# A change to a kernel

A Trainium2 kernel in Tile. Each change is traced through the code before it is run; then its result is given, and at the end why.

## The inputs

The reference program's inputs, by name, type and shape:

~~~text
x: float32 [4, 512, 512]
ctx_2048: float32 [4, 64, 512]
itok_Sx4_0_63: int32 [512, 4]
g_xattn: float32 [2]
g_ffn: float32 [2]
L0_xattn_desc_router: float32 [64, 512]
L0_xattn_W_q: float32 [512, 512]
L0_xattn_b_q: float32 [512]
L0_ffn_gate_w: float32 [32, 512]
L0_ffn_bias: float32 [32]
L0_ffn_w_gate: float32 [32, 256, 512]
L0_ffn_w_up: float32 [32, 256, 512]
L0_ffn_w_down: float32 [32, 512, 256]
L0_ffn_sg: float32 [256, 512]
L0_ffn_su: float32 [256, 512]
L0_ffn_sd: float32 [512, 256]
L1_ffn_router_w: float32 [8, 512]
L1_ffn_gate_w: float32 [8, 512, 352]
L1_ffn_up_w: float32 [8, 512, 352]
L1_ffn_down_w: float32 [8, 352, 512]
L1_ffn_s_gate_w: float32 [512, 704]
L1_ffn_s_gate_b: float32 [704]
L1_ffn_s_up_w: float32 [512, 704]
L1_ffn_s_up_b: float32 [704]
L1_ffn_s_down_w: float32 [704, 512]
L1_ffn_s_down_b: float32 [512]
~~~

## The kernel

This version passes the check below. Parts that the changes do not touch are left out, as marked.

~~~python
import math
from contextlib import ExitStack
import concourse.bass as bass
import concourse.tile as tile
from concourse import mybir
from concourse._compat import with_exitstack
from concourse.masks import make_identity
F32 = mybir.dt.float32
I32 = mybir.dt.int32
AF = mybir.ActivationFunctionType
ALU = mybir.AluOpType
AX = mybir.AxisListType
PSUM = bass.MemoryType.PSUM
DRAM = bass.MemoryType.DRAM
P = 128
B, S, D = 4, 512, 512
T = B * S
NT = T // P
TB = S // P
DC = D // P
N = 64
KSET = 4
HEADS = 16
HD = D // HEADS
E0, K0, I0, CAP = 32, 6, 256, 192
SCALE0 = 1.5
# ... lines 27 to 45 stand in the diff
f2 h0 t0 j t0*2 f2 m2 h0 m2 t0*2 m2*3 n1 h1 e0 h1*2 g0*2 h1*3 t1 r0 t1*2 h1*2 e0*2 t1 e0 t1*2 r0 e0 r0 t1*2
# ... lines 47 to 55 stand in the diff
PLACE = {t: (g, j) for g, ts in enumerate(GROUPS) for j, t in enumerate(ts)}
EPS = 1e-5
BIG = 3.0e38
SENT = -3.3e38
HIT = 3.3e38
EXP = [1.000000032258689, 0.4999999419164143, 0.16666430800008777, 0.041668004726484326,
       0.008374195651311374, 0.0013843606757282282]
# ... lines 63 to 73 left out
):
    nc = tc.nc
    V, A, G, PE = nc.vector, nc.scalar, nc.gpsimd, nc.tensor
    const = ctx.enter_context(tc.tile_pool(name="const", bufs=1))
    dram = ctx.enter_context(tc.tile_pool(name="dram", bufs=1, space=DRAM))
    sm = ctx.enter_context(tc.tile_pool(name="sm", bufs=2))
    work = ctx.enter_context(tc.tile_pool(name="work", bufs=2))
# ... lines 81 to 87 stand in the diff
    y4_dram = dram.tile([2 * T, D], F32, name="y4_dram")
    xs = [const.tile([P, D], F32, name=f"x{t}") for t in range(NT)]
    lnT = [const.tile([P, DC, S], F32, name=f"lnT{g}") for g in range(B)]
    descT_sb = const.tile([P, DC, N], F32, name="descT_sb")
    nc.sync.dma_start(out=descT_sb, in_=descT)
    wq_sb = []
    for ec in range(DC):
        wq = work.tile([P, D], F32, name=f"wq{ec}", tag="row", bufs=NROW)
        nc.sync.dma_start(out=wq, in_=w_q[ec * P : (ec + 1) * P, :])
        wq_sb.append(wq)
# ... lines 98 to 109 left out
    for g in range(B):
        if g % 2 == 0:
            for h in range(2):
                nc.sync.dma_start(out=lnT[g + h], in_=xT[g + h])
        for t in GROUPS[g]:
            nc.sync.dma_start(out=xs[t], in_=x[t * P : (t + 1) * P, :])
# ... lines 116 to 128 left out
    G.affine_select(
        out=tri, in_=ones, compare_op=ALU.is_gt, fill=0.0, base=0,
        pattern=[[1, P]], channel_multiplier=-1,
# ... lines 132 to 134 left out
    tokid = const.tile([P, NT], I32, name="tokid")
    G.iota(tokid, pattern=[[P, NT]], base=0, channel_multiplier=1)
    tok1 = const.tile([P, NT], F32, name="tok1")
    G.tensor_scalar(tok1, tokid, 1.0, None, ALU.add)
    scope12 = ExitStack()
    sm12 = scope12.enter_context(tc.tile_pool(name="sm12", bufs=1))
    tri1 = sm12.tile([P, P], F32, name="tri1")
    G.tensor_tensor(tri1, tri, ident, ALU.add)
    ident2 = sm12.tile([P, N], F32, name="ident2")
    G.tensor_tensor(ident2, ident[:, :N], ident[:, N:], ALU.add)
    iota_i = sm12.tile([P, N], I32, name="iota_i")
    G.iota(iota_i, pattern=[[1, N]], base=0, channel_multiplier=0)
    iota_f = sm12.tile([P, N], F32, name="iota_f")
# ... lines 148 to 158 stand in the diff
    G.memset(odd[:, :, 2], 1.0)
    expert_i = sm12.tile([P, NQ, 3], I32, name="expert_i")
    G.iota(expert_i, pattern=[[2, NQ], [0, 3]], base=0, channel_multiplier=0)
    expert = const.tile([P, NQ, 3], F32, name="expert")
    G.tensor_copy(expert, expert_i)
    G.tensor_tensor(expert, expert, odd, ALU.add)
# ... lines 165 to 176 stand in the diff
    flat0 = wall.rearrange("p w n -> p (w n)")
    wbuf0 = [flat0[:, w * W0 : (w + 1) * W0] for w in range(NW0)]
    def rsqrt_near(y, w, a):
        q = w[1]
        V.tensor_scalar(y.bitcast(I32), a.bitcast(I32), -0.5, 1597463007.0, ALU.mult, ALU.add)
        V.tensor_tensor(w[0], y, y, ALU.mult)
        V.tensor_tensor(w[0], w[0], a, ALU.mult)
# ... lines 184 to 195 left out
    def exp_parts(e, c, m, q):
# ... lines 197 to 199 left out
        V.tensor_scalar(m, m, magic, None, ALU.subtract)
# ... lines 201 to 211 left out
    def transposed(dst, src, name, part=slice(0, P)):
# ... lines 213 to 225 left out
    before = ExitStack()
    ENG = mybir.EngineType
    before.enter_context(tc.manual_schedule(engines={ENG.PE, ENG.DVE, ENG.Activation}))
    inv_sqrt_d = 1.0 / math.sqrt(D)
    NP = 2 * TB
    def tiles2(p):
        return [GROUPS[2 * p + a][k] for k in range(B) for a in range(2)]
    zero = work.tile([P, D], F32, name="zero", tag="row", bufs=NROW)
    G.memset(zero, 0.0)
# ... lines 235 to 241 stand in the diff
    itok_f = sm12.tile([P, TB, KSET], F32, name="itok_f")
    V.tensor_copy(itok_f, itok_sb)
    mask, bm = chain[:, 0, :].rearrange("p (g n) -> p g n", n=N), sm12.tile([P, TB, N], F32, name="bm")
    hit = chain[:, 1:5, :].rearrange("p a n -> p (a n)").rearrange("p (k g n) -> p k g n", k=KSET, n=N)
    for k in range(KSET):
        G.tensor_tensor(
            hit[:, k], iota_f[:, None, :].to_broadcast([P, TB, N]),
            itok_f[:, :, k : k + 1].to_broadcast([P, TB, N]), ALU.subtract,
# ... lines 250 to 253 left out
    V.tensor_scalar(bm, mask, 1.0, BIG, ALU.subtract, ALU.mult)
# ... lines 255 to 266 left out
    msum = sm12.tile([P, 1], F32, name="msum")
    mrow = work.tile([P, D], F32, name="mrow", tag="sg")
    A.activation(mrow, pm, AF.Identity, accum_out=msum)
    V.tensor_scalar(msum, msum, -1.0 / D, None, ALU.mult)
    V.tensor_scalar(mrow, mrow, msum, None, ALU.add)
    bq_desc = sm12.tile([1, N], F32, name="bq_desc")
# ... lines 273 to 277 left out
    mT = sm12.tile([P, DC, N], F32, name="mT")
    A.copy(mT, pmt[:, :DC, :])
    V.scalar_tensor_tensor(
        mask, pmt[:, None, DC, :].to_broadcast([P, TB, N]), inv_sqrt_d, mask, ALU.mult, ALU.mult
    )
    V.tensor_tensor(bm, bm, mask, ALU.add)
    s1 = sm12.tile([P, NP, N + 6], F32, name="s1")
    G.memset(s1[:, :, N:], SENT)
    v1, rep1 = [sm12.tile([P, NP, 8], F32, name=n) for n in ("v1", "rep1")]
    G.memset(rep1, SENT)
    PARTS = [[0], [1], [2, 3]]
# ... lines 289 to 291 left out
    def look1(u):
        n = len(tiles1(u))
        s6 = sm12.tile([P, n, 6], F32, name=f"s61_{u}", tag=f"s61_{u}")
        mv = stats1[u] = sm12.tile([P, n, 2], F32, name=f"mv1_{u}", tag=f"mv1_{u}")
        for j, t in enumerate(tiles1(u)):
            V.bn_stats(s6[:, j, :], xs[t])
            V.bn_aggr(mv[:, j, :], s6[:, j, :])
            yield
    def score1(p):
        pss = ps.tile([P, S], F32, name=f"pss{p}", tag="g")
        for c in range(DC):
            for a in range(2):
                PE.matmul(
                    pss[a * N : (a + 1) * N, :], lhsT=mT[:, c, :], rhs=lnT[2 * p + a][:, c, :],
# ... lines 306 to 308 left out
        sT = work.tile([P, S], F32, name=f"sT{p}", tag="sg")
# ... lines 310 to 314 left out
    def pick1(u):
        na = len(PARTS[u])
        n = B * na
        a = sm12.tile([P, 3, n], F32, name=f"a1_{u}", tag="a1", bufs=2)
# ... lines 319 to 324 left out
        p, a0 = divmod(PARTS[u][0], 2)
        V.tensor_tensor(
            sv, scores1[p].rearrange("p k (a n) -> p a k n", n=N)[:, a0 : a0 + na],
            rs.rearrange("p (a k) -> p a k", a=na)[:, :, :, None].to_broadcast([P, na, B, N]), ALU.mult,
        )
        g = PARTS[u][0]
        V.tensor_tensor(sv, sv, bm[:, g : g + na, None, :].to_broadcast([P, na, B, N]), ALU.add)
# ... lines 332 to 334 left out
        V.tensor_tensor(d, v[:, :, 1], v[:, :, 0], ALU.subtract)
# ... lines 336 to 341 left out
        wa = wa1[u] = sm12.tile([P, n, N], F32, name=f"wa{u}", tag=f"wa{n}")
        V.tensor_tensor(wa, s[:, :, :N], v[:, :, 0:1].to_broadcast([P, n, N]), ALU.is_equal)
        V.tensor_tensor(wa, wa, r[:, :, None].to_broadcast([P, n, N]), ALU.max)
# ... lines 345 to 347 left out
    norms2 = [sm12.tile([P, 5, NP], F32, name=f"n2_{p}") for p in range(2)]
    def mix1(u):
        na = len(PARTS[u])
        p, off = divmod(PARTS[u][0], 2)
# ... lines 352 to 357 left out
        wT = work.tile([P, 2, 2, P], F32, name=f"wT{u}", tag="xnT", bufs=3)
        A.copy(wT[:, :na], pw)
        yield
        def sums(kk, a):
            for r in range(2):
# ... lines 363 to 366 left out
                h = slice(r * N, (r + 1) * N)
                PE.matmul(po, lhsT=wT[h, a, kk, :], rhs=ctx_sb[h, kk, :], start=True, stop=True)
                V.scalar_tensor_tensor(
                    xs[t], po, gates1[u][:, j : j + 1], xs[t], ALU.mult, ALU.add, accum_out=a5[:, 4, i : i + 1]
# ... lines 371 to 373 left out
        def squares(i):
            t = tiles2(p)[i]
            sq = work.tile([P, S], F32, name=f"sq{t}", tag="sg")
            A.activation(sq, xs[t], AF.Square, bias=a5[:, 0, i : i + 1], accum_out=a5[:, 1, i : i + 1])
        for h in range(na):
# ... lines 379 to 382 left out
            means(slice(some[0], some[-1] + 1, some[1] - some[0]))
# ... lines 384 to 386 left out
    def cols(t):
        g, j = PLACE[t]
        return lnT[g][:, :, j * P : (j + 1) * P]
    def norm2(p):
        nm, ss, va, nb, _ = [norms2[p][:, j, :] for j in range(5)]
# ... lines 392 to 397 left out
    def rows2_(p):
        rs, nb = norms2[p]
        for j, t in enumerate(tiles2(p)):
            h = hs[t] = work.tile([P, D], F32, name=f"h{t}", tag="row", bufs=NROW)
            if p == 0:
                A.activation(h, xs[t], AF.Identity, bias=nb[:, j : j + 1], scale=rs[:, j : j + 1])
            else:
                V.tensor_scalar(h, xs[t], rs[:, j : j + 1], nb[:, j : j + 1], ALU.mult, ALU.add)
            nc.sync.dma_start(out=h_dram[t * P : (t + 1) * P, :D], in_=h)
            yield
    def turn2(p):
        for t in tiles2(p):
            transposed(cols(t), hs.pop(t), f"pth{t}")
            yield
    lgs = {}
    def logits2(p):
        pl = ps.tile([P, S], F32, name=f"pl{p}", tag="u")
        for c in range(DC):
            for a in range(2):
                PE.matmul(
                    pl[a * E0 : (a + 1) * E0, :], lhsT=gate0_sb[:, c, :], rhs=lnT[2 * p + a][:, c, :],
# ... lines 419 to 421 left out
        lT = work.tile([P, S], F32, name=f"lT{p}", tag="sg")
# ... lines 423 to 426 left out
        lgs[p] = sm12.tile([P, NP * E0], F32, name=f"lg{p}", tag="lg", bufs=2)
        A.copy(lgs[p], plt.rearrange("p k e -> p (k e)"))
        yield
    s2 = sm12.tile([P, NP, E0 + 2], F32, name="s2")
    G.memset(s2[:, :, E0:], SENT)
    v2, rep2 = [sm12.tile([P, NP, 8], F32, name=n) for n in ("v2", "rep2")]
    G.memset(rep2, SENT)
    sel2 = sm12.tile([P, B, TB, E0], F32, name="sel2")
    rows2 = sm12.tile([P, B, TB, E0], F32, name="rows2")
    G.memset(rows2[:, :, 0, :], 0.0)
    def gate2(p):
        lg, (w, u, z, c, m, q, _) = lgs[p], [chain[:, j, :] for j in range(7)]
# ... lines 439 to 458 left out
        V.tensor_tensor(s2[:, :, :E0], sc, bias0_sb[:, None, :].to_broadcast([P, NP, E0]), ALU.add)
        mr = flat[:, 3 * NP * E0 :][:, : NP * (E0 + 2)].rearrange("p (j e) -> p j e", e=E0 + 2)
        top_picks(s2, K0, E0, v2, rep2, mr)
        sel = sel2[:, :, 2 * p : 2 * p + 2, :]
        V.tensor_scalar(
            sel, mr.rearrange("p (k a) e -> p k a e", a=2)[:, :, :, :E0], HIT, None, ALU.is_equal
        )
        if p == 0:
            V.tensor_copy(rows2[:, :, 1, :], sel2[:, :, 0, :])
            V.tensor_tensor(rows2[:, :, 2, :], sel2[:, :, 0, :], sel2[:, :, 1, :], ALU.add)
        else:
            V.tensor_tensor(rows2[:, :, 3, :], rows2[:, :, 2, :], sel2[:, :, 2, :], ALU.add)
        yield
        sc4 = sc.rearrange("p (k a) e -> p k a e", a=2)
        V.tensor_tensor(sc4, sc4, sel, ALU.mult)
        r = sm12.tile([P, NP], F32, name=f"r2_{p}", tag="r2")
        V.tensor_reduce(r, sc, AX.X, ALU.add)
        V.reciprocal(r, r)
        V.tensor_scalar(r, r, SCALE0, gf[:, 0:1], ALU.mult, ALU.mult)
        wts = sm12.tile([P, B, 2, E0], F32, name=f"wts{p}", tag="wts")
        V.tensor_tensor(
            wts.rearrange("p k a e -> p (k a) e"), sc, r[:, :, None].to_broadcast([P, NP, E0]), ALU.mult
# ... lines 481 to 485 left out
    def load_w0(w, wgu_d, wd_d):
        wgu = wbuf0[w % NW0][:, : 2 * DC * I0].rearrange("p (c i) -> p c i", c=DC)
        wd = wbuf0[w % NW0][:, 2 * DC * I0 :].rearrange("p (c d) -> p c d", d=D)
# ... lines 489 to 496 left out
    def shared0(g, wgu, wd, early):
        it = work.tile([P, I0 // P, S], F32, name=f"it0s_{g}", tag="it")
        for ic in range(I0 // P):
            pg = ps.tile([P, S], F32, name=f"pg0s_{g}_{ic}", tag="g")
            pu = ps.tile([P, S], F32, name=f"pu0s_{g}_{ic}", tag="u")
            for i0, p_ in ((0, pg), (I0, pu)):
                for c in range(DC):
                    PE.matmul(
                        p_, lhsT=wgu[:, c, i0 + ic * P : i0 + (ic + 1) * P], rhs=lnT[g][:, c, :],
# ... lines 506 to 508 left out
            sg = work.tile([P, 512], F32, name=f"sg0s_{g}_{ic}", tag="sg")
# ... lines 510 to 518 left out
        for j, t in enumerate(GROUPS[g]):
            po = ps.tile([P, D], F32, name=f"po0s_{t}", tag="o")
            if early:
                PE.matmul(po, lhsT=ident, rhs=xs[t], start=True, stop=False)
# ... lines 523 to 527 left out
            if early:
                A.copy(xs[t], po)
            else:
                V.tensor_tensor(xs[t], po, xs[t], ALU.add)
            yield
    def run(steps):
        for _ in steps:
            pass
    def filler():
        while True:
            pj = ps_t.tile([P, DC, P], F32, name="pj", tag="pt")
            PE.matmul(pj.rearrange("p c t -> p (c t)"), lhsT=ones, rhs=ctx_sb[:, 0, :], start=True, stop=True)
            yield
    def in_steps(order, does):
        does = does | {"j": filler()}
        for what in order.split():
            what, _, n = what.partition("*")
# ... lines 545 to 551 stand in the diff
    look2 = const.tile([P, NT2], I32, name="look2")
    tok2 = const.tile([P, NT2], F32, name="tok2")
    slots2 = slot_no.rearrange("p q r -> p (q r)")
    get2 = const.tile([P, NT2], I32, name="get2")
    rows_of = const.tile([P, NT, 8], I32, name="rows_of")
    key2, kept2 = [
# ... lines 558 to 560 left out
    def count2():
        V.tensor_tensor(row_sum, rows2[:, :, 3, :], sel2[:, :, 3, :], ALU.add)
        for k in range(B):
            V.tensor_tensor(upto[:, k + 1, :], upto[:, k, :], row_sum[:, k, :], ALU.add)
        V.tensor_tensor(rows2, rows2, upto[:, :B, None, :].to_broadcast([P, B, TB, E0]), ALU.add)
        yield
        ptot = ps.tile([P, NT, E0], F32, name="ptot", tag="g")
        PE.matmul(ptot[:, : NT - 1, :], lhsT=ones, rhs=prior[:, 1:, :], start=True, stop=True)
        PE.matmul(ptot[:, NT - 1, :], lhsT=ones, rhs=upto[:, B, :], start=True, stop=True)
        yield
        pcnt = ps.tile([P, B, P], F32, name="pcnt", tag="u")
        for k in range(B):
            PE.matmul(pcnt[:, k, :], lhsT=sel2[:, k, :, :], rhs=tri1, start=True, stop=False)
            PE.matmul(pcnt[:, k, :], lhsT=rows2[:, k, :, :], rhs=ones, start=False, stop=True)
        counts = work.tile([P, B, P], F32, name="counts", tag="row", bufs=NROW)
        A.copy(counts, pcnt)
        nc.sync.dma_start(out=cnt_dram[: NT * E0, :].rearrange("(k p) t -> p k t", p=P), in_=counts)
        yield
        ppos = ps.tile([P, NT, E0], F32, name="ppos", tag="o")
        PE.matmul(ppos, lhsT=tri, rhs=sel2.rearrange("p k j e -> p (k j) e"), start=True, stop=False)
        PE.matmul(ppos, lhsT=ones, rhs=prior, start=False, stop=True)
# ... lines 582 to 590 stand in the diff
            V.scalar_tensor_tensor(
                lookf[p_, :, r], in_tile[p_, h, s_::2], float(E0), expert[p_, :, r], ALU.mult, ALU.add
            )
        V.tensor_copy(look2, lookf.rearrange("p q r -> p (q r)"))
        V.scalar_tensor_tensor(
            tok2, lookf.rearrange("p q r -> p (q r)"), float(P // E0), neg4e.rearrange("p q r -> p (q r)"),
# ... lines 597 to 612 stand in the diff
    for p in range(2):
        does |= {f"b{p}": score1(p), f"n{p}": norm2(p), f"h{p}": rows2_(p), f"t{p}": turn2(p), f"g{p}": logits2(p)}
        does |= {f"r{p}": gate2(p), f"e{p}": shared0(p, *ws0, True)}
    for u in range(len(PARTS)):
        does |= {f"c{u}": look1(u), f"f{u}": pick1(u), f"m{u}": mix1(u)}
    in_steps(FIRST_ORDER, does)
    before.close()
# ... lines 620 to 640 left out
    def parts0(i):
        q, r = divmod(i, 3)
        if r == 1:
            return [(slice(0, HC), 2 * q), (slice(HC, P), 2 * q + 1)]
        return [(slice(0, P), 2 * q + r // 2)]
    def weights0(e):
        weights[e] = load_w0(1 + e, wgu0[e], wd0[e])
    FIND = [range(0, 2), range(2, 4)] + [range(i, i + 4) for i in range(4, NT2, 4)]
    found = {}
    def find0(k):
        found[k] = work.tile([P, 4, P], F32, name=f"found{k}", tag="xn")
        for j, i in enumerate(FIND[k]):
            G.indirect_dma_start(
# ... lines 654 to 657 left out
                bounds_check=(NT + 1) * E0 - 1,
# ... lines 659 to 661 left out
    def count0(k):
        c, n, f = slice(FIND[k][0], FIND[k][-1] + 1), len(FIND[k]), found.pop(k)
        V.tensor_tensor(f[:, :n], f[:, :n], slots2[:, c, None].to_broadcast([P, n, P]), ALU.is_le)
        tok = tok2[:, c]
        ct = sm.tile([P, 4], F32, name=f"ct{k}", tag="ct")
        V.tensor_reduce(ct[:, :n], f[:, :n], AX.X, ALU.add)
        V.tensor_tensor(tok, tok, ct[:, :n], ALU.add)
        V.tensor_scalar(get2[:, c], tok, float(T - 1), None, ALU.min)
    def get0(i):
        rows0[i] = work.tile([P, D + E0], F32, name=f"xb{i}", tag="row", bufs=NROW)
        G.indirect_dma_start(
# ... lines 673 to 676 left out
            bounds_check=T - 1,
            oob_is_err=False,
        )
    xbTs = [lnT[q][:, :, : 3 * P] for q in range(2)]
    H0 = P + HC
    def in0(i):
        q, r = divmod(i, 3)
        xb = rows0.pop(i)
        transposed(xbTs[q % 2][:, :, r * P : (r + 1) * P], xb, f"ptb{i}")
        share[i] = sm.tile([P, 1], F32, name=f"share{i}", tag="share", bufs=8)
        for p_, e in parts0(i):
            V.tensor_copy(share[i][p_, :], xb[p_, D + e : D + e + 1])
    def up0(e):
        q, s_ = divmod(e, 2)
        x_ = xbTs[q % 2][:, :, s_ * H0 : (s_ + 1) * H0]
        two = [ps.tile([P, 2, H0], F32, name=f"{n}{e}", tag=n) for n in "gu"]
        for a, p_ in enumerate(two):
            for ic in range(2):
                for c in range(DC):
                    PE.matmul(
                        p_[:, ic, :], lhsT=weights[e][0][:, c, a * I0 + ic * P : a * I0 + (ic + 1) * P],
                        rhs=x_[:, c, :], start=(c == 0), stop=(c == DC - 1),
                    )
        sg = work.tile([P, 2, H0], F32, name=f"sgb{e}", tag="sg")
        A.activation(sg, two[0], AF.Silu)
        its[e] = work.tile([P, 2, H0], F32, name=f"itb{e}", tag="it")
        V.tensor_tensor(its[e], two[1], sg, ALU.mult)
    def down0(i):
        po = ps.tile([P, D], F32, name=f"pob{i}", tag="o")
        for ic in range(I0 // P):
            for p_, e in parts0(i):
                n = p_.stop - p_.start
                at = (P if e % 2 == 0 else 0) if n < P else (0 if e % 2 == 0 else HC)
                PE.matmul(
                    po[p_, :], lhsT=its[e][:, ic, at : at + n], rhs=weights[e][1][:, ic, :],
                    start=(ic == 0), stop=(ic == I0 // P - 1),
                )
        y = work.tile([P, D], F32, name=f"y{i}", tag="row", bufs=NROW)
        V.tensor_scalar(y, po, share.pop(i), None, ALU.mult)
        return y
    def mean3(b):
        pmn = ps.tile([P, D], F32, name=f"pmn{b}", tag="o")
        h = slice(b % 2 * N, (b % 2 + 1) * N)
        PE.matmul(pmn, lhsT=inv_n[h, :], rhs=ctx_sb[h, b // 2, :], start=True, stop=True)
        for t in range(b * TB, (b + 1) * TB):
            n = N if t % TB == TB - 1 else P
            V.scalar_tensor_tensor(xs[t][:n, :], pmn[:n, :], gx[:n, 1:2], xs[t][:n, :], ALU.mult, ALU.add)
# ... lines 724 to 734 left out
    k2 = sm12.tile([P, NT, 8], F32, name="k2")
    for t in range(NT):
        V.max(out=k2[:, t, :], in_=key2[:, t, :])
    V.tensor_scalar(rows_of, k2, -1.0, zrow[:, 0, 0:1], ALU.mult, ALU.add)
    some = [t for t in range(NT) if FETCH[t] < K0]
    over = sm12.tile([P, len(some)], F32, name="over")
    for j, t in enumerate(some):
        V.tensor_scalar(over[:, j : j + 1], k2[:, t, FETCH[t] : FETCH[t] + 1], 0.0, None, ALU.is_gt)
    beyond = const.tile([P, 1], I32, name="beyond")
    mean3(0)
    mean3(1)
    count0(2)
    get0(4)
    get0(5)
# ... lines 749 to 754 stand in the diff
        k = (i + 6) // 4 + 1
        if i % 4 == 2 and k < len(FIND):
            count0(k)
            find = find0(k + 1) if k + 1 < len(FIND) else iter(())
        if i + 6 < NT2:
            get0(i + 6)
        next(find, None)
        y = down0(i)
        e = 2 * q + NW0 - 1 + r
        if r and e < E0:
# ... lines 765 to 771 stand in the diff
            pov = ps.tile([P, len(some)], F32, name="pov", tag="o")
            PE.matmul(pov, lhsT=ones, rhs=over, start=True, stop=True)
            n_over = sm12.tile([P, 1], F32, name="n_over")
            V.tensor_reduce(n_over, pov, AX.X, ALU.add)
            V.tensor_copy(beyond, n_over)
    in0(0)
    in0(1)
# ... lines 779 to 789 stand in the diff
        after0(i)
# ... lines 791 to 805 stand in the diff
    sel4 = [c4.tile([P, T2, E1], F32, name=f"sel4_{i}") for i in range(2)]
    for i in range(2):
        G.memset(s4[i][:, :, E1:], SENT)
        G.memset(rep4[i], SENT)
    prior4 = c4.tile([P, NT + 1, E1], F32, name="prior4")
    G.memset(prior4[:, 0, :], 0.0)
    base_i = c4.tile([P, E1], I32, name="base_i")
    G.iota(base_i, pattern=[[-T, E1]], base=E1 * T, channel_multiplier=0)
    base4 = c4.tile([P, E1], F32, name="base4")
    G.tensor_copy(base4, base_i)
    ent = c4.tile([P, NT, 2, 2], F32, name="ent")
    ent_i = c4.tile([P, NT, 2], I32, name="ent_i")
    for i in range(2):
        for k in range(2):
            g, g2 = TURN[2 * i : 2 * i + 2]
            G.iota(
                ent_i[:, i * T2 : (i + 1) * T2, k].rearrange("p (g j) -> p g j", g=2),
                pattern=[[(g2 - g) * P, 2], [TB * P, TB]], base=1 + k * T + g * P, channel_multiplier=1,
# ... lines 824 to 826 left out
    for h in range(2):
        G.affine_select(
            out=cmask[h * N : (h + 1) * N, :], in_=ones[h * N : (h + 1) * N, :N], compare_op=ALU.is_ge,
            fill=0.0, base=0, pattern=[[-1, N]], channel_multiplier=1,
# ... lines 831 to 839 left out
    G.iota(
        tile_i[:, :NTS].rearrange("p (k w) -> p k w", w=NW), pattern=[[1, NTS // NW], [NTS // NW, NW]],
        base=0, channel_multiplier=0,
    )
    G.iota(tile_i[:, NTS:], pattern=[[1, NT4 - NTS]], base=NTS, channel_multiplier=0)
    stats4 = [c4.tile([P, 3, TB], F32, name=f"st4_{g}") for g in range(B)]
    def look4(t):
        g, j = PLACE[t]
        V.tensor_scalar(stats4[g][:, 1, j : j + 1], stats4[g][:, 0, j : j + 1], -1.0 / D, None, ALU.mult)
        sq = work.tile([P, D], F32, name=f"sq4_{t}", tag="xn")
# ... lines 850 to 880 stand in the diff
        V.tensor_scalar(a[:, 0, :], stats4[g][:, 2, :], 1.0 / D, EPS, ALU.mult, ALU.add)
        rs = rsqrt(a[:, 0, :], TB, f"ln4_{tag}")
        V.tensor_tensor(a[:, 1, :], stats4[g][:, 1, :], rs, ALU.mult)
        return rs, a[:, 1, :]
    rows4n = {}
    def norm4(g):
        rs, nb = scales4(g, f"d{g}")
        for j, t in enumerate(GROUPS[g]):
            yield
            rows4n[t] = work.tile([P, D], F32, name=f"xn4_{t}", tag="row", bufs=NROW)
            A.activation(rows4n[t], xs[t], AF.Identity, bias=nb[:, j : j + 1], scale=rs[:, j : j + 1])
            nc.sync.dma_start(out=h4_dram[t * P : (t + 1) * P, :], in_=rows4n[t])
        yield
    def turn_in4(g):
        for t in GROUPS[g]:
            transposed(cols(t), rows4n.pop(t), f"pt4_{t}")
            yield
    def logits4(g):
        pl = ps.tile([P, S], F32, name=f"pl4_{g}", tag="u")
        for c in range(DC):
            PE.matmul(pl[32 * c : 32 * c + 32, :], lhsT=gate1p[:, c, :], rhs=lnT[g][:, c, :], start=True, stop=True)
        lT = work.tile([P, S], F32, name=f"lT4_{g}", tag="xn")
# ... lines 903 to 907 left out
        def take():
            i, h = divmod(TURN.index(g), 2)
            h = slice(h * TB, (h + 1) * TB)
            s, v8, rep, mr, sel = [v[i][:, h] for v in (s4, v84, rep4, mr4, sel4)]
# ... lines 912 to 917 left out
            V.tensor_scalar(sel, mr[:, :, :E1], HIT, None, ALU.is_equal)
            n = TURN.index(g) * TB
            for j in range(TB):
                V.tensor_tensor(prior4[:, n + j + 1, :], prior4[:, n + j, :], sel[:, j, :], ALU.add)
# ... lines 922 to 927 left out
    def route4(i):
        pos = places4(i)
        yield
        s, v8, sel = s4[i], v84[i], sel4[i]
        key = sm4.tile([P, T2, E1], F32, name=f"key4_{i}", tag="key4", bufs=1)
        V.scalar_tensor_tensor(
            key, pos, -1.0, base4[:, None, :].to_broadcast([P, T2, E1]), ALU.mult, ALU.add
        )
        V.tensor_tensor(key, key, sel, ALU.mult)
        k8 = sm4.tile([P, T2, 8], F32, name=f"k84_{i}", tag="k84", bufs=1)
# ... lines 938 to 940 left out
        V.tensor_scalar(slot, k8[:, :, 0:2], -1.0, float(E1 * T), ALU.mult, ALU.add)
        yield
        p = sm4.tile([P, T2, E1], F32, name=f"p4_{i}", tag="p4", bufs=1)
        a = sm4.tile([P, T2, E1], F32, name=f"a4_{i}", tag="a4", bufs=1)
        V.tensor_tensor(a, s[:, :, :E1], v8[:, :, 0:1].to_broadcast([P, T2, E1]), ALU.subtract)
        exp_neg(p.rearrange("p t e -> p (t e)"), a.rearrange("p t e -> p (t e)"), T2 * E1, "d")
        yield
        V.tensor_tensor(p, p, sel, ALU.mult)
        r = sm4.tile([P, T2], F32, name=f"r4_{i}", tag="r4")
        V.tensor_reduce(r, p, AX.X, ALU.add)
        V.reciprocal(r, r)
        V.tensor_scalar(r, r, gf[:, 1:2], None, ALU.mult)
        V.tensor_tensor(p, p, r[:, :, None].to_broadcast([P, T2, E1]), ALU.mult)
        yield
        for k in range(2):
            V.tensor_tensor(a, key, k8[:, :, k : k + 1].to_broadcast([P, T2, E1]), ALU.is_equal)
            V.tensor_tensor(a, a, p, ALU.mult)
            V.tensor_reduce(ent[:, i * T2 : (i + 1) * T2, k, 1], a, AX.X, ALU.add)
        yield
        for n in range(T2):
            for k in range(2):
                d = G.indirect_dma_start(
# ... lines 963 to 966 left out
                    bounds_check=E1 * T - 1,
                    oob_is_err=False,
                )
                tc.declare_no_dep(d.ins, group="slot4", reason="slots are distinct")
                tc.add_to_no_dep_group("slot4", d.ins)
            if n % 2:
                yield
    gb_sb = c4.tile([P, 2, 3], F32, name="gb_sb")
    ub_sb = c4.tile([P, 2, 3], F32, name="ub_sb")
# ... lines 976 to 994 stand in the diff
    inv_sqrt_hd = 1.0 / math.sqrt(HD)
    queries = []
    def query3():
        rs, nb = scales4(B - 1, "q")
        for j, t in enumerate(GROUPS[B - 1]):
            q = work.tile([P, D], F32, name=f"q{t}", tag="row", bufs=NROW)
            A.activation(q, xs[t], AF.Identity, bias=nb[:, j : j + 1], scale=rs[:, j : j + 1])
            queries.append(q)
    def stage3(pair):
        bs = pairs3[pair]
        last = GROUPS[B - 1][2 * pair : 2 * pair + 2]
        qs = queries[2 * pair : 2 * pair + 2]
        qT2 = work.tile([P, 2, DC, N], F32, name=f"qT{pair}", tag="xnT", bufs=3)
        qTs = [qT2[:, j] for j in range(2)]
# ... lines 1009 to 1015 stand in the diff
        kbs, vbs = zip(*[kv3[b] for b in bs])
        for half in range(2):
            pq = ps.tile([P, 8, N], F32, name=f"pq{pair}_{half}", tag="gu"[half])
            for j, b in enumerate(bs):
                for cc in range(2):
                    c = 2 * half + cc
# ... lines 1022 to 1025 left out
            pqs.append(pq)
        yield
        for half, pq in enumerate(pqs):
            V.scalar_tensor_tensor(
                at[:, 8 * half : 8 * half + 8, :], pq, inv_sqrt_hd,
                cmask[:, None, :].to_broadcast([P, 8, N]), ALU.mult, ALU.mult,
            )
        V.tensor_tensor(at, at, cneg[:, None, :].to_broadcast([P, HEADS, N]), ALU.add)
        mx = sm.tile([P, HEADS], F32, name=f"mx{pair}", tag="mx")
        V.tensor_reduce(mx, at, AX.X, ALU.max)
        V.tensor_tensor(at, at, mx[:, :, None].to_broadcast([P, HEADS, N]), ALU.subtract)
        A.activation(at, at, AF.Exp)
        yield
        V.tensor_reduce(mx, at, AX.X, ALU.add)
        V.reciprocal(mx, mx)
        V.tensor_tensor(at, at, mx[:, :, None].to_broadcast([P, HEADS, N]), ALU.mult)
        yield
        for half in range(2):
            pt = ps_t.tile([P, 4, P], F32, name=f"pta{pair}_{half}", tag="pt")
            for r in range(4):
                h0 = 8 * half + 2 * r
                PE.transpose(pt[:, r, :], at[:, h0 : h0 + 2, :].rearrange("p h k -> p (h k)"), ident)
            A.copy(aT[:, 4 * half : 4 * half + 4, :], pt)
        pas = []
        for j, b in enumerate(bs):
            pa = ps.tile([P, D], F32, name=f"pa{b}", tag="o")
            for r in range(HEADS // 2):
                PE.matmul(
                    pa[N:P, r * 2 * HD : (r + 1) * 2 * HD],
                    lhsT=aT[:, r, j * N : (j + 1) * N], rhs=vbs[j][:, r, :, :], start=True, stop=True,
                )
            pas.append(pa)
        yield
        for t, pa in zip(last, pas):
            g, j = PLACE[t]
            V.scalar_tensor_tensor(
                xs[t][N:, :], pa[N:, :], gx[N:, 1:2], xs[t][N:, :], ALU.mult, ALU.add,
                accum_out=stats4[g][N:, 0, j : j + 1],
            )
            look4(t)
        yield
    def shared4(u, w, g, wd2=None):
        wgu, wd = views_s4(u, w)
        it = work.tile([P, 3, S], F32, name=f"it1_{u}_{g}", tag="it")
        for ic in range(3):
            pg = ps.tile([P, S], F32, name=f"pg1_{u}_{g}_{ic}", tag="g")
            pu = ps.tile([P, S], F32, name=f"pu1_{u}_{g}_{ic}", tag="u")
            parts = [(slice(0, P), slice(0, S))]
            if u == 0 and ic == 2:
                parts = [(slice(h * N, (h + 1) * N), slice(h * S // 2, (h + 1) * S // 2)) for h in range(2)]
            n = S // len(parts)
            i = slice(ic * P, min(ic * P + P, IS[u]))
            for a, p_ in enumerate((pg, pu)):
                for c in range(DC):
                    for m, k in parts:
                        PE.matmul(
                            p_[m, :n], lhsT=wgu[:, a, c, i], rhs=lnT[g][:, c, k], start=(c == 0), stop=(c == DC - 1)
                        )
            yield
            sg = work.tile([P, S], F32, name=f"sg1_{u}_{g}_{ic}", tag="sg")
# ... lines 1086 to 1090 left out
        for j in range(TB // 2):
            two = (j, j + TB // 2)
            pos = [ps.tile([P, D], F32, name=f"po1_{u}_{g}_{k}", tag="o") for k in two]
# ... lines 1094 to 1100 left out
            if u == 0:
                for h, po in enumerate(pos):
                    h = slice(h * N, (h + 1) * N)
                    PE.matmul(po, lhsT=it[h, 2, j * P : (j + 1) * P], rhs=wd[h, 2, :], start=False, stop=True)
            for po, k in zip(pos, two):
                t = GROUPS[g][k]
                V.scalar_tensor_tensor(xs[t], po, gf[:, 1:2], xs[t], ALU.mult, ALU.add)
                if u == 1:
                    nc.sync.dma_start(out=out[t * P : (t + 1) * P, :], in_=xs[t])
                yield
    def gather(out_, src, idx, n):
        G.indirect_dma_start(
# ... lines 1113 to 1116 left out
            bounds_check=n - 1,
# ... lines 1118 to 1127 left out
    def plan4():
        total4 = ps.tile([P, E1], F32, name="total4", tag="o")
        PE.matmul(total4, lhsT=ones, rhs=prior4[:, NT, :], start=True, stop=True)
# ... lines 1131 to 1133 left out
        ntl, first = plan[:, 0, :], plan[:, 1, :]
        V.tensor_scalar(ntl, total4, 1.0 / P, 0.5 - 1.0 / (2 * P), ALU.mult, ALU.add)
        V.tensor_scalar(ntl, ntl, magic, magic, ALU.add, ALU.subtract)
        V.memset(first, 0.0)
        for e in range(1, E1):
            V.tensor_tensor(first[:, e : e + 1], first[:, e - 1 : e], ntl[:, e - 1 : e], ALU.add)
# ... lines 1140 to 1145 left out
        V.tensor_scalar(eid, tile_f, first[:, 1:2], None, ALU.is_ge)
        for e in range(2, E1):
            V.scalar_tensor_tensor(eid, tile_f, first[:, e : e + 1], eid, ALU.is_ge, ALU.add)
        yield
        used_f = c4.tile([P, 1], F32, name="used_f")
        V.tensor_tensor(used_f, first[:, E1 - 1 :], ntl[:, E1 - 1 :], ALU.add)
# ... lines 1152 to 1154 left out
        V.tensor_scalar(eid, eid, float(P), part_f, ALU.mult, ALU.add)
        V.scalar_tensor_tensor(wrow, same, float(4 * E1 * P), eid, ALU.mult, ALU.add)
        yield
        V.tensor_scalar(ntl, ntl, -1.0, float(T // P), ALU.mult, ALU.add)
        column, more = tile_f, c4.tile([P, NT4], F32, name="more")
        for e in range(1, E1):
            V.tensor_scalar(more, tile_c, first[:, e : e + 1], ntl[:, e - 1 : e], ALU.is_ge, ALU.mult)
# ... lines 1162 to 1166 left out
        G.dma_start(out=tab4, in_=slot_dram.rearrange("(c p) k -> c p k", p=P))
# ... lines 1168 to 1174 left out
        V.tensor_scalar(gatf, slots[:, 0, :], 1.0, 1.0, ALU.max, ALU.subtract)
        V.tensor_scalar(putf, gatf, float(T), -float(T), ALU.is_ge, ALU.mult)
        V.tensor_tensor(gat4, gatf, putf, ALU.add)
        yield
        V.tensor_scalar(putf, slots[:, 0, :], 0.0, float(4 * T), ALU.is_equal, ALU.mult)
# ... lines 1180 to 1183 left out
    def logs(g):
        lg = logits4(g)
        next(lg)
        yield
        take = next(lg)
# ... lines 1189 to 1212 left out
    d4 = ctx.enter_context(tc.tile_pool(name="d4", bufs=1))
# ... lines 1214 to 1220 left out
    def rows4(i):
        xrs[i] = work.tile([P, D], F32, name=f"xr{i}", tag="row", bufs=NROW)
        gather(xrs[i], h4_dram, gat4[:, i : i + 1], T)
    def in4(i):
        xrTs[i] = work.tile([P, DC, P], F32, name=f"xrT{i}", tag="xnT", bufs=3)
        x32 = work.tile([P, DC, B4, 32], F32, name=f"x32_{i}", tag="row", bufs=NROW)
        A.copy(x32, xrs.pop(i).rearrange("p (r c d) -> p c r d", r=B4, c=DC))
        transposed(xrTs[i], x32.rearrange("p c r d -> p (c r d)"), f"ptr{i}")
    def pair_rows4(i):
        rp = d4.tile([P, 2, D], F32, name=f"rp{i}", tag="rp", bufs=3)
        for j in range(2):
            gather(rp[:, j, :], h4_dram, gat4[:, i + j : i + j + 1], T)
        q = d4.tile([P, 2, B4, P], F32, name=f"q{i}", tag="q", bufs=2)
# ... lines 1234 to 1240 left out
    def in4_blocks(i):
        xrTs[i] = work.tile([P, DC, P], F32, name=f"xrT{i}", tag="xnT", bufs=3)
        V.transpose(
            out=xrTs[i].rearrange("p c (a t) -> p a c t", a=B4),
            in_=xqs.pop(i).rearrange("p a (c t) -> p a c t", t=32),
        )
    def up4(i):
        (wgu, _), xbT = views4(at4[i]), xrTs.pop(i)
        pg = ps.tile([P, I1], F32, name=f"pgr{i}", tag="g")
        pu = ps.tile([P, I1], F32, name=f"pur{i}", tag="u")
        for a, p_ in enumerate((pg, pu)):
            for c in range(DC):
                PE.matmul(p_, lhsT=xbT[:, c, :], rhs=wgu[:, a, c, :], start=(c == 0), stop=(c == DC - 1))
        sg = work.tile([P, 512], F32, name=f"sgr{i}", tag="sg")
# ... lines 1255 to 1257 left out
    def turn4(i, tag="it"):
        pt = ps_t.tile([P, 3, P], F32, name=f"pti{i}", tag="pt")
        it = work.tile([P, 3, P], F32, name=f"itr{i}", tag=tag)
        sg = sgs.pop(i)
        for ic, (i0, ni) in enumerate(chunks):
# ... lines 1263 to 1266 left out
    def down4(i):
        (_, wd), it = views4(at4[i]), its.pop(i)
        po = ps.tile([P, D], F32, name=f"por{i}", tag="o")
        for ic, (i0, ni) in enumerate(chunks):
            PE.matmul(po, lhsT=it[:ni, ic, :], rhs=wd[:ni, ic, :], start=(ic == 0), stop=(ic == 2))
        yr = work.tile([P, D], F32, name=f"yr{i}", tag="row", bufs=NROW)
        V.tensor_tensor(yr, po, half_db, ALU.add)
        d = G.indirect_dma_start(
# ... lines 1275 to 1278 left out
            bounds_check=2 * T - 1,
# ... lines 1280 to 1283 left out
    after = [shared4(1, W5, g, wd2) for g in range(B)]
# ... lines 1285 to 1314 left out
    for _ in range(3):
# ... lines 1316 to 1327 left out
            yr = work.tile([P, D], F32, name=f"y4_{t}_{k}", tag="row", bufs=NROW)
            nc.sync.dma_start(out=yr, in_=y4_dram[k * T + t * P : k * T + (t + 1) * P, :])
            V.tensor_tensor(xs[t], xs[t], yr, ALU.add)
    for steps in after:
# ... lines 1332 to 1396 left out
def kernel(**inputs):
# ... lines 1398 to 1401 left out
    for name, a in _host_layout(inputs).items():
        arrays[f"in_{name}_dram"] = a
        args.append(
            nc.dram_tensor(f"in_{name}_dram", a.shape, mybir.dt.from_np(a.dtype), kind="ExternalInput").ap()
        )
    args.append(nc.dram_tensor("out_0_dram", (T, D), F32, kind="ExternalOutput").ap())
# ... lines 1408 to 1411 left out
~~~

## The check

Each version is built for the chip and then run in the instruction-level simulator with its race detector on. The run must end, and the outputs must be finite and agree with the reference within bounds. A version can fail by a data race, a semaphore race, a deadlock, NaN or inf, wrong values, a read of memory that it has not written, or a refusal by the build. The simulator fills memory that was never written with NaN and refuses most reads of bytes that still belong to an earlier tile. Tile gives a tile its slot at its first write; tiles of one tag take their slots in the order in which the code first writes them, while other ready work may be reordered; a deadlock over slots is found when the kernel is built. The race detector takes semaphore waits and drains, with what follows from them, as order. Queue order serves between TensorE's matmuls and transposes, except in the row-tile case below; on another engine it does not order a compute instruction's write after an earlier compute instruction's read, whatever the distance. It also counts as data races, when nothing orders them, two engines on one PSUM bank and 32-partition quadrant, reads included; two matmuls from different row tiles of one tiling mode into one bank and quadrant; and two Pool instructions in which different Q7 cores both read or both write the same 16 partitions, the cores being counted from each operand's start partition. A wait on an engine's compute instruction covers its earlier compute instructions. Most reads of SBUF or PSUM bytes last written under another tensor's name are refused, padding included.

## Change 1, to the kernel above

~~~diff
--- before.py
+++ after.py
@@ -27,19 +27,20 @@
 LIMIT0 = 10.0
 HC = CAP - P
 NT2 = 3 * E0 // 2
-NSLOT = E0 * CAP
+YS = 2 * CAP + 1
+NS = E0 // 2 * YS
 E1, I1 = 8, 352
 NT4 = (2 * T + E1 * (P - 1)) // P
 NTS = 2 * T // P + E1 // 2
 NCOL4 = E1 * T // P
-FETCH = [K0] * 9 + [5, 4, 3, 3, 3, 2, 2]
+ALL = 9
+FETCH = [K0] * ALL + [5, 4, 3, 3, 3, 2, 2]
 NROW = 9
 ORDER = """
-e2 k e2 s e2*2 s*4 e2*2 s*4 e3 s k s e3 s e2 s e2 s*4 e3*2 s*2 n2 s*2 e3 s e3 n2*2 t2 s e3 n2*2 s e3 s t2*3 l2
-s*8 d2 s*3 d2 l2*2 q s*2 d2 s d2 a0 s d2*2 s*2 a0 a1 s a0 d2*2 s*4 d2 a0*2 d2 s*2 a0 s k a1 s*7 n0*4 s t0*2 n0
-t0*2 a1 l0 s l0 s*2 d0 l0 s r0 a1 s*3 d0 a1*2 n3 s r0 d0*2 s*2 d0 n3*3 s r0 n3 s d0 r0 s d0 t3 d0 t3 s*5 n1
-t3*2 r0*4 n1 d0 n1*3 l3 t1*4 l3 l1*2 l3 d3 r0 l1 d0 r1 p r1*3 d3*2 r1 d3*3 r1*4 p d3 p*4 w d1 d3 w d1 d3*2
-d1*3 p*2 d1*4 p d1
+e3 k*3 s*9 e3*2 s*7 e3 s*2 e3 s e3 s e3 s e3 s e2 s q s*3 e2 n0 a0 a1 e2 s*6 n0*4 s*3 e2 t0*4 a0 l0 s*3 a0
+e2*2 s*2 e2*2 a1 a0 n1 s*2 a1 l0 d0 n1*4 d0 s*2 l0 a0 t1*4 l1 d0 s*4 a0 a1 s*4 n2 d0 l1 a1 d0 l1 d0 a1 n2*4 d0*2
+n3 d0*2 t2*4 l2 n3*4 d1 r0*2 d1 l2*2 t3*4 l3 d1 r0 l3*2 d1*2 r1 p r0*2 d1 r1 p d1*2 r0*4 r1 d1*2 r1*2 d2 p d2 p*2
+d2 r1*4 d2*3 w*2 p d2*4 d3 p d3 p*2 d3*8
 """
 FIRST_ORDER = """
 c0*4 c1*2 b0*2 f0 c1 f0*2 m0 c1 f1 j m0*2 b1 c2*2 f1 j f1 c2 m1*2 b1 m1 c2 j c2*4 n0 h0 t0 h0*3 f2 h0 t0*2 h0
@@ -47,9 +48,13 @@
 g1*2 e0 r0*2 r1*4 o e1 e0 j e1*2 e0 o*2 e1 j o e1 r1 o e1*3 o*2
 """
 NYK = 7
+AHEAD = [3, 7, 0, 4, 8, 6, 2, 5, 1]
+NAHEAD = 30
+LATE = "3 7 11 11 15 0 0 4 4 4 8 8 3 7 11 15 8 12 12 12 5 5 5 1 1 1 9 9 9 9 9 13 13 13 6 6 2 2 10 10 10 14 2 6 10 14"
 NW = 3
 NW0 = 4
 WROW = 2 * DC * I1
+FROM = 41
 IS = [2 * P + P // 2, 3 * P]
 GROUPS = [[TB * b + g for b in range(B)] for g in range(TB)]
 EARLY = 2
@@ -81,7 +86,7 @@
     ps_t = ctx.enter_context(tc.tile_pool(name="ps_t", bufs=2, space=PSUM))
     ps = ctx.enter_context(tc.tile_pool(name="ps", bufs=2, space=PSUM))
     h_dram = dram.tile([T, D + E0], F32, name="h_dram")
-    y_dram = dram.tile([NSLOT + P, D], F32, name="y_dram")
+    y_dram = dram.tile([NS + P, D], F32, name="y_dram")
     cnt_dram = dram.tile([(NT + 1) * E0, P], F32, name="cnt_dram")
     h4_dram = dram.tile([T, D], F32, name="h4_dram")
     slot_dram = dram.tile([E1 * T, 2], F32, name="slot_dram")
@@ -148,11 +153,11 @@
     G.tensor_copy(iota_f, iota_i)
     NQ = NT2 // 3
     slot_no = const.tile([P, NQ, 3], F32, name="slot_no")
-    for r in range(3):
+    for r, way, first, p_ in ((0, 1, -1, slice(0, P)), (1, 1, P - 1, slice(0, HC)), (1, -1, 2 * P, slice(HC, P)), (2, -1, P, slice(0, P))):
         G.tensor_scalar(
-            slot_no[:, :, r], tok1[:, 0:1].to_broadcast([P, NQ]), -1.0 + (P if r == 1 else 0), None, ALU.add
-        )
-    G.tensor_scalar(slot_no[HC:, :, 1], slot_no[HC:, :, 1], -float(HC), None, ALU.add)
+            slot_no[p_, :, r], tok1[p_, 0:1].to_broadcast([p_.stop - p_.start, NQ]), float(way), float(first),
+            ALU.mult, ALU.add,
+        )
     odd = const.tile([P, NQ, 3], F32, name="odd")
     G.memset(odd, 0.0)
     G.memset(odd[HC:, :, 1], 1.0)
@@ -165,12 +170,12 @@
     neg4e = const.tile([P, NQ, 3], F32, name="neg4e")
     G.tensor_scalar(neg4e, expert, -float(P // E0), None, ALU.mult)
     zrow_i = sm12.tile([P, NQ, 2], I32, name="zrow_i")
-    G.iota(zrow_i, pattern=[[-3 * P, NQ], [-2 * P, 2]], base=NSLOT, channel_multiplier=1)
+    G.iota(zrow_i, pattern=[[-YS, NQ], [-2 * CAP, 2]], base=NS, channel_multiplier=1)
     zrow = sm12.tile([P, NQ, 2], F32, name="zrow")
     G.tensor_copy(zrow, zrow_i)
-    back = sm12.tile([P, NQ, 2], F32, name="back")
-    G.memset(back, 0.0)
-    G.memset(back[:, :, 1], float(CAP))
+    way = sm12.tile([P, NQ, 2], F32, name="way")
+    G.memset(way, -1.0)
+    G.memset(way[:, :, 1], 1.0)
     wall = const.tile([P, NW, WROW + 3 * D], F32, name="wall")
     wbuf = [wall[:, w, :] for w in range(NW)]
     W0 = 2 * DC * I0 + I0 // P * D
@@ -235,7 +240,8 @@
     full = sm12.tile([E0, P], F32, name="full")
     G.memset(full, float(4 * T))
     nc.sync.dma_start(out=cnt_dram[NT * E0 :, :], in_=full)
-    nc.sync.dma_start(out=y_dram[NSLOT:, :], in_=zero)
+    nc.sync.dma_start(out=y_dram[NS:, :], in_=zero)
+    nc.sync.dma_start(out=y_dram[:NS, :].rearrange("(q r) d -> r q d", r=YS)[CAP], in_=zero[:NQ, :])
     nc.sync.dma_start(out=slot_dram.rearrange("(c p) k -> c (p k)", p=P), in_=zero[:, : 2 * P])
     chain = sm12.tile([P, 7, NP * E0], F32, name="chain")
     flat = chain.rearrange("p a n -> p (a n)")
@@ -545,7 +551,7 @@
             for _ in range(int(n or 1)):
                 next(does[what])
         for what, steps in does.items():
-            assert what == "j" or next(steps, None) is None
+            assert what == "j" or next(steps, steps) is steps, what
     upto = sm12.tile([P, B + 1, E0], F32, name="upto")
     G.memset(upto[:, 0, :], 0.0)
     row_sum = sm12.tile([P, B, E0], F32, name="row_sum")
@@ -582,9 +588,14 @@
         yield
         ended = flat[:, : NT * E0]
         in_tile = sm12.tile([P, 2, E0], F32, name="in_tile")
-        for h in range(2):
-            V.tensor_scalar(ended, ptot.rearrange("p t e -> p (t e)"), slot_no[:, 0, h : h + 1], None, ALU.is_le)
-            V.tensor_reduce(in_tile[:, h, :], ended.rearrange("p (t e) -> p e t", e=E0), AX.X, ALU.add)
+        for s_ in range(2):
+            V.tensor_scalar(
+                ended.rearrange("p (t e) -> p t e", e=E0)[:, :, s_::2], ptot[:, :, s_::2],
+                slot_no[:, 0, 2 * s_ : 2 * s_ + 1], None, ALU.is_le,
+            )
+        V.tensor_reduce(in_tile[:, 0, :], ended.rearrange("p (t e) -> p e t", e=E0), AX.X, ALU.add)
+        V.tensor_scalar(ended, ptot.rearrange("p t e -> p (t e)"), slot_no[:, 0, 1:2], None, ALU.is_le)
+        V.tensor_reduce(in_tile[:, 1, :], ended.rearrange("p (t e) -> p e t", e=E0), AX.X, ALU.add)
         yield
         lookf = sm12.tile([P, NQ, 3], F32, name="lookf")
         for r, h, s_, p_ in ((0, 0, 0, slice(0, P)), (2, 0, 1, slice(0, P)), (1, 1, 0, slice(0, HC)), (1, 1, 1, slice(HC, P))):
@@ -597,16 +608,15 @@
             ALU.mult, ALU.add,
         )
         yield
-        back_, zrow_ = [
-            v.rearrange("p q s -> p (q s)")[:, None, :].to_broadcast([P, NT, E0]) for v in (back, zrow)
+        way_, zrow_ = [
+            v.rearrange("p q s -> p (q s)")[:, None, :].to_broadcast([P, NT, E0]) for v in (way, zrow)
         ]
-        V.scalar_tensor_tensor(key2, ppos, float(P), back_, ALU.is_ge, ALU.mult)
-        V.tensor_tensor(key2, key2, ppos, ALU.subtract)
-        V.scalar_tensor_tensor(
-            kept2, ppos, float(CAP), sel2.rearrange("p k j e -> p (k j) e"), ALU.is_lt, ALU.mult
-        )
+        sel = sel2.rearrange("p k j e -> p (k j) e")
+        V.scalar_tensor_tensor(key2, ppos, float(CAP), way_, ALU.min, ALU.mult)
         V.tensor_tensor(key2, key2, zrow_, ALU.add)
-        V.tensor_tensor(key2, key2, kept2, ALU.mult)
+        V.scalar_tensor_tensor(kept2[:, ALL:], ppos[:, ALL:], float(CAP), sel[:, ALL:], ALU.is_lt, ALU.mult)
+        V.tensor_tensor(key2[:, :ALL], key2[:, :ALL], sel[:, :ALL], ALU.mult)
+        V.tensor_tensor(key2[:, ALL:], key2[:, ALL:], kept2[:, ALL:], ALU.mult)
         yield
     ws0 = load_w0(0, wsgu0, wsd0)
     does = {"o": count2()}
@@ -749,6 +759,12 @@
     find = find0(3)
     next(find)
     next(find)
+    def late(i, n):
+        if i >= FROM:
+            for _ in range(n):
+                if len(coming) == NYK - 1:
+                    add4()
+                ask4(i)
     def after0(i):
         nonlocal find, ws0
         q, r = divmod(i, 3)
@@ -765,7 +781,11 @@
             weights0(e)
         elif r and e == E0:
             ws0 = load_w0(1 + E0, wsgu0, wsd0)
-        nc.sync.dma_start(out=y_dram[i * P : (i + 1) * P, :], in_=y)
+        for n in range(0, P, HC if r == 1 else P):
+            at = q * YS + r * P + (n > 0 or r == 2) + n
+            m = HC if r == 1 else P
+            nc.sync.dma_start(out=y_dram[at : at + m, :], in_=y[n : n + m, :])
+        late(i, NYK - 1 if i == FROM else 3)
         if i in (5, 11):
             mean3(2 + i // 6)
         if i == 17:
@@ -779,11 +799,13 @@
     up0(0)
     in0(2)
     weights0(NW0 - 1)
-    for q in range(E0 // 2):
+    coming = []
+    def pair0(q):
         i = 3 * q
         if q:
             after0(i - 1)
         up0(2 * q + 1)
+        late(i - 1, 2)
         if i + 3 < NT2:
             in0(i + 3)
             in0(i + 4)
@@ -791,15 +813,16 @@
         after0(i + 1)
         if i + 3 < NT2:
             up0(2 * q + 2)
+            late(i + 1, 2)
             in0(i + 5)
-    after0(NT2 - 1)
+    for q in range(FROM // 3):
+        pair0(q)
     scope12.close()
     c4 = ctx.enter_context(tc.tile_pool(name="c4", bufs=1))
     sm4 = ctx.enter_context(tc.tile_pool(name="sm4", bufs=2))
     scope3 = ExitStack()
     between = scope3.enter_context(tc.tile_pool(name="between", bufs=1))
-    TURN = [2, 0, 3, 1]
-    FIRST = [6, 2, 14, 10, 3, 11, 15, 7, 0, 4, 8, 12, 5, 1, 9, 13]
+    TURN = [0, 1, 2, 3]
     T2 = 2 * TB
     s4, mr4 = [[c4.tile([P, T2, E1 + 6], F32, name=f"{n}_{i}") for i in range(2)] for n in ("s4", "mr4")]
     v84, rep4 = [[c4.tile([P, T2, 8], F32, name=f"{n}_{i}") for i in range(2)] for n in ("v84", "rep4")]
@@ -850,31 +873,48 @@
         A.activation(
             sq, xs[t], AF.Square, bias=stats4[g][:, 1, j : j + 1], accum_out=stats4[g][:, 2, j : j + 1]
         )
-    def fetch(t, k):
-        yk = between.tile([P, D], F32, name=f"yk{t}_{k}", tag="yk", bufs=NYK)
+    def fetch(t, k, pool, tag, bufs, rows=NS + P):
+        yk = pool.tile([P, D], F32, name=f"yk{t}_{k}", tag=tag, bufs=bufs)
         G.indirect_dma_start(
             out=yk,
             out_offset=None,
-            in_=y_dram[:, :],
+            in_=y_dram[:rows, :],
             in_offset=bass.IndirectOffsetOnAxis(ap=rows_of[:, t, k : k + 1], axis=0),
-            bounds_check=NSLOT + P - 1,
+            bounds_check=rows - 1,
             oob_is_err=False,
         )
         return yk
+    def open_after(i):
+        q, r = divmod(i, 3)
+        return 2 * (NQ - 1 - q) + (2, 1, 0)[r]
+    ready = [min(i for i in range(NT2) if open_after(i) < K0 - k) for k in range(K0)]
+    todo = [(t, k) for k in range(K0) for t in AHEAD][:NAHEAD]
+    for t in map(int, LATE.split()):
+        todo.append((t, sum(t == t_ for t_, _ in todo)))
+    assert sorted(todo) == [(t, k) for t in range(NT) for k in range(FETCH[t])]
+    def ask4(i):
+        if todo:
+            t, k = todo.pop(0)
+            rows = NS + P
+            if i < NT2 - 1:
+                assert t < ALL and ready[k] <= i
+                q, r = divmod(ready[k], 3)
+                rows = q * YS + (P, 2 * P + 1, YS)[r]
+            coming.append((t, k, fetch(t, k, between, "yk", NYK, rows)))
+    def add4():
+        t, k, yk = coming.pop(0)
+        g, j = PLACE[t]
+        if k < FETCH[t] - 1:
+            V.tensor_tensor(xs[t], xs[t], yk, ALU.add)
+        else:
+            V.scalar_tensor_tensor(
+                xs[t], xs[t], 1.0, yk, ALU.mult, ALU.add, accum_out=stats4[g][:, 0, j : j + 1]
+            )
+            look4(t)
     def sums4():
-        todo = [(t, k) for t in FIRST for k in range(FETCH[t])]
-        coming = [fetch(*todo[n]) for n in range(NYK)]
-        for n, (t, k) in enumerate(todo):
-            g, j = PLACE[t]
-            if k < FETCH[t] - 1:
-                V.tensor_tensor(xs[t], xs[t], coming.pop(0), ALU.add)
-            else:
-                V.scalar_tensor_tensor(
-                    xs[t], xs[t], 1.0, coming.pop(0), ALU.mult, ALU.add, accum_out=stats4[g][:, 0, j : j + 1]
-                )
-                look4(t)
-            if n + NYK < len(todo):
-                coming.append(fetch(*todo[n + NYK]))
+        while coming:
+            add4()
+            ask4(NT2 - 1)
             yield
     def scales4(g, tag):
         a = sm4.tile([P, 2, TB], F32, name=f"va4_{tag}", tag="va4", bufs=3)
@@ -976,19 +1016,28 @@
     nc.sync.dma_start(out=gb_sb, in_=sgb1)
     nc.sync.dma_start(out=ub_sb, in_=sub1)
     def keys3(b):
-        kb = between.tile([P, DC, 4, N], F32, name=f"kb{b}", tag="kb", bufs=2)
-        vb = between.tile([P, HEADS // 2, 2, HD], F32, name=f"vb{b}", tag="vb", bufs=2)
+        if b < 2:
+            kb = between.tile([P, DC, 4, N], F32, name=f"kb{b}", tag="kb", bufs=2)
+            vb = between.tile([P, HEADS // 2, 2, HD], F32, name=f"vb{b}", tag="vb", bufs=2)
+        else:
+            w = wbuf0[0][:, b % 2 * W0 // 2 :][:, : W0 // 2]
+            kb = w[:, : DC * 4 * N].rearrange("p (c h n) -> p c h n", h=4, n=N)
+            vb = w[:, DC * 4 * N :].rearrange("p (g h d) -> p g h d", h=2, d=HD)
         nc.sync.dma_start(out=kb, in_=kblk[b])
         nc.sync.dma_start(out=vb, in_=vblk[b])
         return kb, vb
+    spare = [lnT[3], wbuf0[2][:, : DC * S].rearrange("p (c s) -> p c s", s=S)]
     pairs3 = [(2 * pair, 2 * pair + 1) for pair in range(2)]
     kv3 = {}
+    for q in range(FROM // 3, NQ):
+        pair0(q)
+    after0(NT2 - 1)
     loop.close()
     by_hand.close()
     with tc.If(nc.values_load(beyond[0:1, :], min_val=0, max_val=P * NT) > 0):
         for t in some:
             for k in range(FETCH[t], K0):
-                V.tensor_tensor(xs[t], xs[t], fetch(t, k), ALU.add)
+                V.tensor_tensor(xs[t], xs[t], fetch(t, k, work, "row", NROW), ALU.add)
     by_hand.enter_context(tc.manual_schedule(engines={ENG.PE, ENG.DVE}))
     cneg = c4.tile([P, N], F32, name="cneg")
     V.tensor_scalar(cneg, cmask, 1.0, 10000.0, ALU.subtract, ALU.mult)
@@ -1009,7 +1058,7 @@
         for qT, q, t in zip(qTs, qs, last):
             transposed(qT, q, f"ptq{t}", part=slice(P - N, P))
         yield
-        at_, aT_ = [lnT[1 + 2 * pair][:, c : c + 2, :] for c in (0, 2)]
+        at_, aT_ = [spare[pair][:, c : c + 2, :] for c in (0, 2)]
         at = at_.rearrange("p c (h k) -> p (c h) k", k=N)
         aT = aT_.rearrange("p c (r m) -> p (c r) m", m=P)
         pqs = []
~~~

### Trace

1. The diff, hunk by hunk.
 - Constants: YS=385, NS=6160, ALL=9, AHEAD/LATE/NAHEAD, FROM=41, new ORDER.
 - `y_dram` has NS+128 rows.
 - `slot_no` is built from (r, way, first, partitions).
 - `zrow` changes steps and base; `way` replaces `back`.
 - A zero row per expert pair is written to `y_dram`.
 - The closing assertion of `in_steps` is stricter.
 - `count2` computes `ended`, `key2` and `kept2` differently.
 - `late` is added, and `after0` writes y at new rows.
 - The loop becomes `pair0`, split at pair 13 around the opening of `c4` and `between`.
 - `fetch`, `ask4`, `add4` and `sums4` are new or changed; TURN changes.
 - `keys3` puts b>=2 in `wbuf0[0]`; `spare` replaces `lnT[1]`/`lnT[3]`; the `tc.If` fetch uses tag "row".

2. Row map. The `after0` offset is `q * YS + r * P + (n > 0 or r == 2) + n`. For q=0: r=0 writes 0..127; r=1 writes 128..191 and 193..256; r=2 writes 257..384. Row 192 is left for the zero row: `rearrange("(q r) d -> r q d", r=YS)[CAP]` is [16, 512], and `zero[:NQ, :]` matches it. For q=15, r=2 the range is 6032..6159, and NS is 6160. Every row is written exactly once.

3. Do slots agree with rows? `tok1[:,0]` is p+1. r=0 gives p. r=1 low gives p+128. r=1 high gives 255-p: partition 64 is slot 191, row 193. r=2 gives 127-p: partition 0 is slot 127, row 257. So the odd expert has row = 385q+384-slot throughout. All these operands are SBUF with start partitions 0 or 64. They agree.

4. Keys. `rows_of` is -key + NS + p. Even expert: key = -min(pos,192)+NS-385q+p, so the row is 385q+min. Odd expert: key = +min+NS-385q-384+p, so the row is 385q+384-min. At min=192 both give 385q+192, the zero row. The smallest selected key is at q=15, odd, p=0, pos=0: 1, still positive. An unselected key is 0, row NS+p, which is zero. Both orders are monotone in expert number, so `V.max` sorts by expert; two overflows in one pair give equal keys, both the zero row. The values stay below 2^24.

5. `count2`: even columns compare with `slot_no[:,0,0:1]`, odd with `[2:3]` (127-p), both halves written before the reduce. The second pass uses `[1:2]`, whose two partition halves match the `lookf` split at HC. The PSUM operand `ppos` is the only PSUM input in its instruction. `kept2[:, :9]` is no longer written; the printed readers use `kept2[:, ALL:]` only.

6. Early gathers: can one read a row before it is written? `open_after` is 6 at i=39, 5 at 40, 4 at 41, 4 at 42, 3 at 43, 2 at 44, 1 at 46, 0 at 47. So `ready` = 40, 41, 43, 44, 46, 47. Tiles t<9 always carry six selected keys. If fewer than 6-k experts are open, the k-th smallest is closed. For k=0: q=13, r=1, rows = 5005+257 = 5262; the expert is at most 26, so the row is at most 5005+192. For k=1: q=13, r=2, rows 5390. The bound holds.

7. Asks by hand. `after0(41)` asks 6 (indices 0..5, k=0); `late(41,2)` reaches 8; `after0(42)` 11; `after0(43)` 14; `late(43,2)` 16; `after0(44)` 19, with index 18 at k=2 (ready 43); `late(44,2)` 21; `after0(45)` 24; `after0(46)` 27; `after0(47)` 30 with k=3, all rows. No ask precedes its ready tile, so the assertion in `ask4` holds. Each `late` follows the y DMA, and the slice `y_dram[:rows, :]` names the rows on which Tile must wait.

8. Names and slots. `late` calls `add4` and `ask4` only from i=41, after they are defined between pairs 12 and 13. `coming` peaks at 6 of 7 slots; each later ask follows an add. Could the Pool queue block the loop? The last `get0` is `get0(47)`, issued in `after0(41)` before its `late`, so no later token gather stands behind a waiting y gather.

9. `scope12.close()` now precedes pairs 13..15. Among the printed lines, `over`, `n_over` and `k2` are used by i=17 or earlier; `slots2`, `tok2`, `get2` and `rows_of` are const. No printed late use of sm12 appears. `between` keeps its tags and sizes.

10. ORDER counts. LATE has 46 entries; with 30 they make 76 = sum of FETCH (54+22). 24 adds are done before `sums4`, leaving 52. The s tokens sum to 9+7+2+4 = 22, then 23, 26, 32, 35, 38, 40, 42, 44, 48, 52. They match. e2 and e3 total 8 each, as in FIRST_ORDER; a 6 each, d 10 each, r 9 each, n 5, t 4, l 3, p 9, w 2, k 3. The visible `count2` has 7 yields against 7 o tokens, so the stricter assertion holds there. The generators for k, w and p are left out; their token totals are unchanged.

11. Final sums against shared adds. Tile 3 ends at index 42, s step 19. e3's fifth step comes before it, after s step 18; with four down steps out of eight, that step adds `xs[3]`. Tiles 7, 11, 15 end at steps 20, 21, 22, each after e3 steps 6, 7, 8. q comes after step 23. Group 0 ends at index 49, step 26, before n0. Group 1 ends at index 63, step 40, before n1. Group 2 ends at steps 49..52; e2 finishes after step 40 and n2 follows 52. Stats are complete each time.

12. Scratch. `spare[0]` is `lnT[3]`: e3 is done before the first a0, and t3 comes after the last a0. `spare[1]` is columns 6144..8191 of `wall`. Expert 29 used `wbuf0[2]` and is finished; `ws0` is (33 % 4)=1, columns 3072..6143, apart. `keys3` takes `wbuf0[0]`, whose last user is expert 31 ((32 % 4)=0); kb is 1024 and vb 512 columns, exactly 1536. Does shared4's weight load overlap? `wbuf[1]` is 4352..8703 and would overlap `spare[1]`; `wbuf[2]` starts at 8704 and would not. The load lines are left out, so no fault can be shown. The w steps follow both attentions.

13. PSUM tags. a0's two "o" tiles (step 5) are read in its step 6, with only t1, l1, d0's third step and s between. a1 does likewise before d0's seventh step. pq tiles hold one slot each of g and u, and l0 takes one u. Order on PE and DVE shows no cycle.

14. The `tc.If`: `coming` holds six yk slots there, and `fetch(t, k, work, "row", NROW)` avoids them. Only tiles t>=9 are added to, and none of these is finished yet.

15. Forecast. The riskiest new access is the partial-row gather during pairs 14 and 15; `ready` with `rows = q * YS + (P, 2 * P + 1, YS)[r]` closes it. What remains is the reuse of `wall` beside unseen loads. No printed line leads to a fault, so a pass is expected.

Verdict before the run: it passes the check (chance of passing: 77 in 100).

### Result

The version passed the check. It also gave the right result on a Trainium2 chip.

## Why change 1 passed

A near version read memory that it had not written, or went out of bounds:

~~~text
RuntimeError: Attempt to read data for sbuf tensor st4_3_2823 (id: 389) accessed memory that's potentially conflicting with
  - chain_206 (line 246, id: 60)
~~~

From that version to this one:

~~~diff
--- before.py
+++ after.py
@@ -552,5 +552,5 @@
                 next(does[what])
         for what, steps in does.items():
-            assert what == "j" or next(steps, None) is None
+            assert what == "j" or next(steps, steps) is steps, what
     upto = sm12.tile([P, B + 1, E0], F32, name="upto")
     G.memset(upto[:, 0, :], 0.0)
@@ -786,5 +786,5 @@
             m = HC if r == 1 else P
             nc.sync.dma_start(out=y_dram[at : at + m, :], in_=y[n : n + m, :])
-        late(i, 3)
+        late(i, NYK - 1 if i == FROM else 3)
         if i in (5, 11):
             mean3(2 + i // 6)
~~~

The easiest place to break is the hand count between early adds and `s` tokens. `late(i, NYK - 1 if i == FROM else 3)` makes the running asks 6, 8, 11, 14, 16, 19, 21, 24, 27, 30. Six stay in `coming`, so 24 of the 76 adds are done before `sums4`, and the 52 `s` tokens do the rest. `q`, whose `scales4(B - 1, "q")` reads `stats4[3]`, follows 23 of them. Tiles 3, 7, 11 and 15 get their last add and `look4` at steps 19 to 22.

The near version had `late(i, 3)`: asks 3, 5, 8 and on to 27, so only 21 adds came early. After 23 `s` steps it had reached index 43, tile 7. Tiles 11 and 15, indices 44 and 45, had no statistics, so `query3` read unwritten columns of `st4_3`, whose bytes last belonged to `chain`, closed with `scope12`. The message names both.

The old assertion let it build: `sums4` yields None, so `next(steps, None) is None` is true for an unfinished generator too. The new `next(steps, steps) is steps` would stop at the 3 missing adds (not run). The rule on reads of an earlier tile's bytes comes from the check and the message; the counts come from the code. The early gathers hold by `ready` and `rows`.

The trace in hindsight. Steps 7, 10 and 11 decided it: 30 asks, 24 early adds, 52 `s` steps, and the group 3 statistics complete before `q`. The near version fails at exactly that point. Step 10 is false in "e2 and e3 total 8 each, as in FIRST_ORDER": each does total 8 in the new ORDER, but FIRST_ORDER holds only e0 and e1, which are `shared0`. In FIRST_ORDER e0 and e1 total 8 each; the old ORDER is where e2 and e3 also total 8 each. The step noted the stricter assertion without saying that the old one missed unfinished generators. The token totals of k, w and p in step 10, the split of the e3 steps in step 11, the late uses of `sm12` in step 9 and the weight load beside `spare[1]` in step 12 rested on left-out lines; the pass settles these for the simulator, and the chip run gave the right result.

To carry over. When work moves out of a hand-ordered generator, recount the items done early plus the tokens left against the total, and check that each reader's token follows the last write it needs. An end check of `next(steps, None) is None` does not detect an unfinished generator that yields None.
